# A change to a kernel

A Trainium2 kernel in raw Bass for eight cores. Each change is traced through the code before it is run; then its result is given, and at the end why.

## The inputs

From the reference program:

~~~python
kernel_name = 'mk_seq_postln_d1_jaxref_2048_d8f579'
~~~

The reference program's inputs, by name, type and shape, before any split over the cores:

~~~text
L0_attn_x: float32 [2, 4096, 2048]
L0_attn_wq_down: float32 [1536, 2048]
L0_attn_wq_up: float32 [2048, 1536]
L0_attn_wq_rope: float32 [1024, 1536]
L0_attn_q_norm_w: float32 [1536]
L0_attn_wkv_down: float32 [512, 2048]
L0_attn_kv_norm_w: float32 [512]
L0_attn_wkv_up: float32 [4096, 512]
L0_attn_wk_rope: float32 [64, 2048]
L0_attn_wo: float32 [2048, 2048]
L0_ffn_router_weight: float32 [8, 2048]
L0_ffn_sh_gate: float32 [8192, 2048]
L0_ffn_sh_up: float32 [8192, 2048]
L0_ffn_sh_down: float32 [2048, 8192]
L0_ffn_r_gate: float32 [1024, 2048]
L0_ffn_r_up: float32 [1024, 2048]
L0_ffn_r_down: float32 [2048, 1024]
~~~

## The kernel

This version passes the check below. Parts that the changes do not touch are left out, as marked.

~~~python
import numpy as np
import ml_dtypes
from contextlib import ExitStack
import concourse.bass as bass
import concourse.mybir as mybir
from concourse.bass_utils import run_bass_kernel_spmd
F32 = mybir.dt.float32
BF16 = mybir.dt.bfloat16
AX = mybir.AxisListType.X
AF = mybir.ActivationFunctionType
ALU = mybir.AluOpType
NH, DN, DR, DV = 16, 128, 64, 128
QR, KVR, D = 1536, 512, 2048
S = 4096
TOK = 1024
EPS_RMS, EPS_LN = 1e-6, 1e-5
SCALE = float(1.0 / np.sqrt(DN + DR))
PI = float(np.pi)
LN1E4 = float(np.log(10000.0))
NDC = D // 128
NRC = QR // 128
NKC = KVR // 128
NGI = 72
NGR = NGI // 8
class Sem:
    __slots__ = ("h", "n")
    def __init__(self, nc, st, name):
        self.h = st.enter_context(nc.semaphore(name))
        self.n = 0
    def inc(self, inst, k=1):
        inst.then_inc(self.h, k)
        self.n += k
    def wait(self, eng):
        if self.n:
            eng.wait_ge(self.h, self.n)
class Tokens:
    def __init__(self, nc, st):
        self.nc, self.st = nc, st
        self.held = {}
    def counter(self, name):
        return Sem(self.nc, self.st, name)
    def done(self, sem_, inst, k=1):
        sem_.inc(inst, k)
        return (sem_, sem_.n)
    def need(self, eng, *tokens):
        for tok in tokens:
            if tok is None:
                continue
            key = (id(eng), id(tok[0]))
            if self.held.get(key, 0) < tok[1]:
                self.held[key] = tok[1]
                eng.wait_ge(tok[0].h, tok[1])
def emit_pro(nc, tk, at, PS, kvc, kr, xb, wkd, wqd, wqu, wqr, knw, qnw, pos,
             qspn, qspp):
    ten, vec, sca, gps, syn = nc.tensor, nc.vector, nc.scalar, nc.gpsimd, nc.sync
    need, done = tk.need, tk.done
    NB, NT = S // 512, S // 128
    X = [at(f"X{i}", [128, NDC * 512], BF16, 40 + 16 * i) for i in range(3)]
    WKD = at("WKD", [128, NDC * 576], BF16, 88)
    WQD = at("WQD", [128, 3 * NDC * 512], BF16, 106)
    qcT = at("qcT", [128, NRC * TOK], BF16, 154)
    wbk = at("wbk", [128, KVR], F32, 178)
    wbq = at("wbq", [128, QR], F32, 180)
    cst = [at(f"cst{i}", [128, KVR], BF16, o) for i, o in
           enumerate((186, 187, 203, 204, 205))]
    kt1 = at("kt1", [128, 256], F32, 188)
    kt2 = at("kt2", [128, 256], F32, 189)
    kst = [at(f"kst{i}", [128, 512], BF16, 190 + i) for i in range(2)]
    CT = at("CT", [128, NT * 32], F32, 192)
    ST = at("ST", [128, NT * 32], F32, 196)
    qst = at("qst", [128, QR], BF16, 200)
    smalls = at("smalls", [128, 224], F32, 206)
    kpos, fi, ifa, ifb, ssk, rk = (smalls[:, 32 * k:32 * k + 32]
                                   for k in range(6))
    ssq, rq = smalls[:, 192:200], smalls[:, 200:208]
    ang, tbo, tbf = (at(f"tb{i}", [128, 1024], F32, 154 + 4 * i)
                     for i in range(3))
    tbk = at("tbk", [128, 1024], mybir.dt.int32, 166)
    c_pe, c_act, c_dve, c_pool = (tk.counter(f"p_{e}")
                                  for e in ("pe", "act", "dve", "pool"))
    d_in = [tk.counter(f"d_in{i}") for i in range(3)]
    d_wk = [tk.counter(f"d_wkd{i}") for i in range(4)]
    d_x0 = [tk.counter(f"d_x0{i}") for i in range(4)]
    d_x = [tk.counter(f"d_x{i}") for i in range(3)]
    d_wq = [tk.counter(f"d_wq{i}") for i in range(3)]
    d_ct = [tk.counter(f"d_ct{i}") for i in range(len(cst))]
    d_kt = [tk.counter(f"d_kt{i}") for i in range(2)]
    d_qt = tk.counter("d_qt")
    d_wr = [tk.counter(f"d_wr{i}") for i in range(2)]
    d_wu = [tk.counter(f"d_wu{i}") for i in range(4)]
    d_rt = [tk.counter(f"d_rt{i}") for i in range(8)]
    d_rs = tk.counter("d_rs")
    d_qs = [tk.counter(f"d_qs{i}") for i in range(4)]
    def pe(inst):
        return done(c_pe, inst)
    def act(inst):
        return done(c_act, inst)
    def dve(inst):
        return done(c_dve, inst)
    def pool(inst):
        return done(c_pool, inst)
    def bank(b, a=0, w=512):
        return PS[:, b * 512 + a:b * 512 + a + w]
    pos_in = done(d_in[0], syn.dma_start(kpos, pos), 16)
    wk_in, x0_in, x_in, wq_in = [], [], {}, []
    def load_x(kb, *after):
        need(gps, *after)
        x_in[kb] = done(d_x[kb % 3], gps.dma_start(
            X[kb % 3][:].rearrange("p (c t) -> p c t", c=NDC),
            xb[kb].rearrange("c p t -> p c t")), 16)
    def load_wq(s, *after):
        need(gps, *after)
        wq_in.append(done(d_wq[s], gps.dma_start(
            WQD[:, s * 8192:(s + 1) * 8192].rearrange("p (c r) -> p c r",
                                                      c=NDC),
            wqd[s].rearrange("c p r -> p c r")), 16))
    for c in range(4):
        if c > 1:
            need(gps, x0_in[c - 2])
        wk_in.append(done(d_wk[c], gps.dma_start(
            WKD[:, c * 2304:(c + 1) * 2304].rearrange("p (c r) -> p c r", c=4),
            wkd[4 * c:4 * c + 4].rearrange("c p r -> p c r")), 16))
        x0_in.append(done(d_x0[c], gps.dma_start(
            X[0][:, c * 2048:(c + 1) * 2048].rearrange("p (c t) -> p c t",
                                                       c=4),
            xb[0, 4 * c:4 * c + 4].rearrange("c p t -> p c t")), 16))
    need(syn, x0_in[0])
    wbk_in = done(d_in[1], syn.dma_start(
        wbk[:], knw.partition_broadcast(128)), 16)
    t = pool(gps.iota(fi, [[1, 32]], channel_multiplier=0,
                      allow_small_or_imprecise_dtypes=True))
    need(gps, t)
    for i in range(2):
        zero_in = pool(gps.memset(kst[i][:], 0.0))
    load_x(1, x0_in[2])
    load_x(2, x0_in[3])
    load_wq(0, x_in[1])
    load_wq(1, x_in[2])
    load_wq(2, wq_in[0])
    need(syn, x_in[1])
    wbq_in = done(d_in[2], syn.dma_start(
        wbq[:], qnw.partition_broadcast(128)), 16)
    c_hi = float(np.float32(LN1E4 / 32.0))
    c_lo = LN1E4 / 32.0 - c_hi
    need(vec, t)
    dve(vec.tensor_scalar(ifa, fi, -c_hi, 0.0, ALU.mult, ALU.add))
    t = dve(vec.tensor_scalar(ifb, fi, -c_lo, 0.0, ALU.mult, ALU.add))
    need(vec, t)
    t = dve(vec.tensor_tensor(ifa, ifa, ifb, ALU.add))
    need(sca, t)
    t = act(sca.activation(ifb, ifa, AF.Exp))
    need(vec, t, pos_in)
# ... lines 153 to 184 left out
    free = {}
    x_used = {}
    rotated = [None]
    ct_done, kt_done, qt_done = [None] * len(cst), [None] * 2, None
    def kv_mm(kb, i, dc, b, kb_, ko):
        xs = X[kb % 3][:, dc * 512 + i * 128:dc * 512 + i * 128 + 128]
        ten.matmul(bank(b), xs, WKD[:, dc * 576:dc * 576 + 512],
                   start=(dc == 0), stop=(dc == NDC - 1))
        return ten.matmul(bank(kb_, ko, 64), xs,
                          WKD[:, dc * 576 + 512:dc * 576 + 576],
                          start=(dc == 0), stop=(dc == NDC - 1))
    def scale_of(r, ss, n, after):
        need(vec, after)
        t = dve(vec.tensor_scalar(r, ss, 1.0 / n, EPS_RMS, ALU.mult, ALU.add))
        need(sca, t)
        t = act(sca.activation(r, r, AF.Sqrt))
        need(vec, t)
        return dve(vec.reciprocal(r, r))
    def kv_norm(n, b, t):
# ... lines 204 to 212 left out
        ct_done[s] = done(d_ct[s], syn.dma_start(
            kvc[:].rearrange("p (c t) -> p c t", c=NKC)
            [:, :, n * 128:(n + 1) * 128], cst[s][:], transpose=True), 16)
    def rotate(src, n, cs, sn, t1, t2, dst, after):
        s4 = src.rearrange("p n (h f) -> p n h f", h=2)
        need(vec, after, rotated[0], *tab_in)
        dve(vec.tensor_tensor(
            t1.rearrange("p (n h f) -> p n h f", h=2, f=32), s4, cs, ALU.mult))
# ... lines 221 to 230 left out
        return t, rotated[0]
    def k_rope(kb, src, after, banks):
        s = kb % 2
        need(vec, kt_done[s], zero_in)
        c4 = CT[:, kb * 128:kb * 128 + 128].rearrange("p (n f) -> p n f", f=32)
        s4 = ST[:, kb * 128:kb * 128 + 128].rearrange("p (n f) -> p n f", f=32)
        t, t2 = rotate(
            src, 4, c4.unsqueeze(2).to_broadcast([128, 4, 2, 32]), s4,
            kt1[:], kt2[:],
            kst[s][:].rearrange("p (n f) -> p n f", f=128), after)
        for b in banks:
            free[b] = t
        need(syn, t2)
        kt_done[s] = done(d_kt[s], syn.dma_start(
            kr[:, kb * 512:kb * 512 + 512].rearrange("k (b q) -> k b q", b=4),
            kst[s][:].rearrange("q (b k) -> q b k", b=4), transpose=True), 16)
    def q_slab(kb, s, b):
        need(ten, wq_in[s], free.get(b))
        for dc in range(NDC):
            mm = ten.matmul(
                bank(b), X[kb % 3][:, dc * 512:dc * 512 + 128],
                WQD[:, s * 8192 + dc * 512:s * 8192 + dc * 512 + 512],
                start=(dc == 0), stop=(dc == NDC - 1))
        x_used[kb] = pe(mm)
    def q_norm(kb, b):
        nonlocal qt_done
        src = bank(b, 0, QR)
        need(sca, x_used[kb], qt_done)
        t = act(sca.activation(qst[:], src, AF.Square,
                               accum_out=ssq[:, kb:kb + 1]))
        t = scale_of(rq[:, kb:kb + 1], ssq[:, kb:kb + 1], QR, t)
        need(vec, t, wbq_in)
        t = dve(vec.scalar_tensor_tensor(
            qst[:], src, rq[:, kb:kb + 1], wbq[:], ALU.mult, ALU.mult))
        free[b] = free[b + 1] = free[b + 2] = t
        need(syn, t)
        qt_done = done(d_qt, syn.dma_start(
            qcT[:].rearrange("p (c t) -> p c t", c=NRC)
            [:, :, kb * 128:(kb + 1) * 128], qst[:], transpose=True), 16)
    def q_down(kb):
        for s in range(3):
            q_slab(kb, s, s)
        q_norm(kb, 0)
    for c in range(4):
        need(ten, wk_in[c], x0_in[c])
        for i in range(4):
            for dc in range(4 * c, 4 * c + 4):
                mm = kv_mm(0, i, dc, i, 4 + i, 0)
            if c == 3:
                kv_norm(i, i, pe(mm))
    t = (c_pe, c_pe.n)
    k_rope(0, PS[:, 2048:4096].rearrange("p (n f) -> p n f", f=512)
           [:, :, 0:64], t, (4, 5, 6, 7))
    def kv_tile(kb, i):
        n = kb * 4 + i
        b, kb_ = 3 + n % 2, 5 + kb % 2
        need(ten, x_in[kb], free.get(b), free.get(kb_) if i == 0 else None)
        for dc in range(NDC):
            mm = kv_mm(kb, i, dc, b, kb_, i * 64)
        t = x_used[kb] = pe(mm)
        kv_norm(n, b, t)
        if i == 3:
            k_rope(kb, bank(kb_, 0, 256).rearrange("p (n f) -> p n f", f=64),
                   t, (kb_,))
    for kb in range(1, 3):
        for i in range(4):
            kv_tile(kb, i)
    for s in range(3):
        q_slab(0, s, s)
        q_slab(1, s, 3 + s)
    load_x(3, x_used[0])
    load_x(4, x_used[1])
    q_norm(0, 0)
    q_norm(1, 3)
    q_down(2)
    load_x(5, x_used[2])
    for kb in range(3, NB):
        kv_tile(kb, 0)
        q_down(kb)
        for i in range(1, 4):
            kv_tile(kb, i)
        if kb + 3 < NB:
            load_x(kb + 3, x_used[kb])
    kv_in = [*ct_done, *kt_done]
    WR = [at(f"WR{i}", [128, NRC * 512], BF16, o) for i, o in
          enumerate((72, 40))]
    WU = [at(f"WU{i}", [128, NRC * 512], BF16, o) for i, o in
          enumerate((56, 88, 124, 136))]
    qt1 = at("qt1", [128, 1024], F32, 148)
    qt2 = at("qt2", [128, 1024], F32, 52)
    rst = [at(f"rst{i}", [128, 1024], BF16, 100 + 2 * i) for i in range(8)]
    rT = [at(f"rT{i}", [128, 1024], BF16, o) for i, o in
          enumerate((*range(178, 192, 2), 84))]
    qns = [at(f"qns{i}", [128, 512], BF16, 68 + i) for i in range(4)]
    wr_in, wu_in = [], []
    for i in range(2):
        need(gps, x_used[NB - 3 + i])
        wr_in.append(done(d_wr[i], gps.dma_start(
            WR[i][:].rearrange("p (c r) -> p c r", c=NRC),
            wqr[i].rearrange("c p r -> p c r")), 16))
    for g in range(4):
        need(gps, x_used[NB - 1])
        wu_in.append(done(d_wu[g], gps.dma_start(
            WU[g][:].rearrange("p (c r) -> p c r", c=NRC),
            wqu[g].rearrange("c p r -> p c r")), 16))
    rt_done, qs_done = [], [None] * 4
    need(syn, *kv_in)
    for i in range(8):
        b = i % 2 * 2
        need(ten, free.get(b), free.get(b + 1), qt_done, *wr_in)
        for s in range(2):
            for rc in range(NRC):
                mm = ten.matmul(
                    bank(b + s), qcT[:, rc * TOK + i * 128:
                                     rc * TOK + i * 128 + 128],
                    WR[s][:, rc * 512:rc * 512 + 512],
                    start=(rc == 0), stop=(rc == NRC - 1))
        t = pe(mm)
        c1 = CT[:, i * 128:i * 128 + 32].unsqueeze(1)
        s1 = ST[:, i * 128:i * 128 + 32].unsqueeze(1)
# ... lines 351 to 357 left out
        rt_done.append(done(d_rt[i], syn.dma_start(
            rT[i][:].rearrange("k (b q) -> k b q", b=8),
            rst[i][:].rearrange("q (b k) -> q b k", b=8), transpose=True), 16))
    rope_done = t2
    n = 0
    for h in range(NH):
        for tt in range(2):
            b, u = 4 + n % 4, n % 4
            n += 1
            need(ten, wu_in[h // 4], free.get(b))
            for rc in range(NRC):
                mm = ten.matmul(
                    bank(b), WU[h // 4][:, rc * 512 + h % 4 * 128:
                                        rc * 512 + h % 4 * 128 + 128],
                    qcT[:, rc * TOK + tt * 512:rc * TOK + tt * 512 + 512],
                    start=(rc == 0), stop=(rc == NRC - 1))
            need(sca, pe(mm), qs_done[u])
            free[b] = act(sca.activation(qns[u][:], bank(b), AF.Copy))
            need(syn, free[b])
            qs_done[u] = done(d_qs[u], syn.dma_start(
                qspn[h, :, tt * 512:tt * 512 + 512], qns[u][:]), 16)
            if 4 <= n < 12:
                i = n - 4
# ... lines 381 to 385 left out
    return {"kv": kv_in, "q": [*qs_done, rs_done, rope_done], "bank": free,
            "x": x_used[NB - 1], "qt": qt_done, "rope": rope_done, "rt": rt_done}
def emit_attn(nc, tk, at, PS, kvc, kr, qspn, qspp, wku, msk, OH,
              rdy):
    ten, vec, sca, gps, syn = nc.tensor, nc.vector, nc.scalar, nc.gpsimd, nc.sync
    need, done = tk.need, tk.done
    VH = [at(f"VH{i}", [128, S], BF16, 72 + 8 * i) for i in range(3)]
    NKB = 12
    KB = at("KB", [128, NKB * 512], BF16, 104)
# ... lines 395 to 398 left out
    P = [at(f"P{i}", [128, 1024], BF16, o) for i, o in
         enumerate((*range(96, 104, 2), *range(172, 192, 2)))]
    NP = len(P)
    qn = [at(f"qnC{i}", [128, TOK], BF16, 192 + 2 * i) for i in range(2)]
# ... lines 403 to 412 left out
    idi = at("idi", [128, 128], F32, 207)
    c_pe, c_act, c_dve, c_pool = (tk.counter(f"a_{e}")
                                  for e in ("pe", "act", "dve", "pool"))
    d_msk = tk.counter("d_msk")
    d_q = [tk.counter(f"d_q{i}") for i in range(2)]
    d_wk = [tk.counter(f"d_wk{i}") for i in range(2)]
    d_tp = [tk.counter(f"d_tp{t}") for t in range(9)]
    def pe(inst):
        return done(c_pe, inst)
    def act(inst):
        return done(c_act, inst)
    def dve(inst):
        return done(c_dve, inst)
    def pool(inst):
        return done(c_pool, inst)
    blocks = []
# ... lines 429 to 431 left out
    NB = len(blocks)
# ... lines 433 to 435 left out
    wk_in, wk_used = {}, {}
    q_in, s_end = {}, {}
    k_in, v_in = {}, {}
    bank = rdy["bank"]
    s_free = [max(bank[2 * i], bank[2 * i + 1], key=lambda t: t[1])
              for i in range(3)]
    f_free = [bank[6], bank[7]]
# ... lines 443 to 446 left out
    pt_in = {}
    pv_used = {}
    o_in = {}
    n_blk = [0]
    def load_wk(g):
        need(gps, wk_used.get(g - 2))
        wk_in[g] = done(d_wk[g % 2], gps.dma_start(
            wkg[g % 2][:].rearrange("p (c o) -> p c o", c=NKC),
            wku_r[:, :, g * 512:(g + 1) * 512]), 16)
    def load_q(h):
        u = h % 2
        need(syn, s_end.get(h - 2))
        done(d_q[u], syn.dma_start(qn[u][:], qspn[h]), 16)
        q_in[h] = done(d_q[u], syn.dma_start(qp[u][0:64, :], qspp[h // 2, h % 2 * 64:h % 2 * 64 + 64]), 16)
    def fbank(f):
        return PS[:, 3072 + f * 512:3584 + f * 512]
    def fill_bank():
        f_last[0] = 1 if pv_left[0] else 1 - f_last[0]
        return f_last[0]
    def kslot(h, blk):
        n = (h * 8 + 7 - blk) % NKB
        return KB[:, n * 512:(n + 1) * 512]
    def evict(on_act, dst, src, tok):
        if on_act:
            need(sca, tok)
            return act(sca.activation(dst, src, AF.Copy))
        need(vec, tok)
        return dve(vec.tensor_copy(dst, src))
    def k_job(h, j, on_act=True):
        f = fill_bank()
        g, hh, blk = h // 2, h % 2, 7 - j
# ... lines 478 to 484 left out
        wk_used[g] = pe(mm)
        f_free[f] = evict(on_act, kslot(h, blk), fbank(f), wk_used[g])
        k_in.setdefault(h, {})[on_act] = f_free[f]
    def vslot(g, kc):
        return VH[(2 * g + kc // 16) % 3][:, kc % 16 * 256:kc % 16 * 256 + 256]
    def v_job(g, i, on_act=True):
        f = fill_bank()
        need(ten, f_free[f], wk_in[g])
# ... lines 493 to 499 left out
        wk_used[g] = pe(mm)
        o = i % 8 * 512
        f_free[f] = evict(on_act, VH[(2 * g + i // 8) % 3][:, o:o + 512],
                          fbank(f), wk_used[g])
        v_in.setdefault(g, {})[on_act] = f_free[f]
    def pv_chunk(h, t0, c):
        Pt = PtA if t0 == 1 else PtB
        lo = max(t0, c + 1) - t0
        if c == 0:
            pv_left[0] = 1
            need(ten, f_free[0], *v_in[h // 2].values(),
                 *(pt_in[(h, t)] for t in range(t0, t0 + 4)))
        for kc in range(4 * c, 4 * c + 4):
            mm = ten.matmul(
                fbank(0)[:, lo * 128:512],
                vslot(h // 2, kc)[:, (h % 2) * 128:(h % 2) * 128 + 128],
                Pt[:, kc * 512 + lo * 128:kc * 512 + 512],
                start=(kc == 0), stop=(kc == 4 * t0 + 11))
        pv_used[(h, t0, c)] = pe(mm)
        if c == t0 + 2:
            pv_left[0] = int(t0 == 5)
            o = h * TOK + (t0 - 1) * 128
            f_free[0] = o_in[(h, t0)] = evict(
                False, OH[:, o:o + 512], fbank(0), pv_used[(h, t0, c)])
    def col(a, h, b, e=1):
        o = (h % 2) * NB + b
        return a[:, o:o + e]
# ... lines 527 to 529 left out
    def s_block(h, b):
# ... lines 531 to 535 left out
        B = PS[:, w3 * 1024:w3 * 1024 + w]
# ... lines 537 to 563 left out
    def exp_block(h, b, w3, pr, B, s_in, nm_in):
# ... lines 565 to 567 left out
        need(sca, s_in, nm_in, p_free[pr])
        s_free[w3] = sum_in[(h, b)] = act(sca.activation(
            P[pr][:, 0:w], B, AF.Exp, bias=col(nm, h, b), scale=SCALE,
            accum_out=col(ssum, h, b)))
        bs = cols_of[t]
        if b == bs[-1] and len(bs) > 1:
            fs_in[(h, t)] = act(sca.activation(
                col(fs, h, bs[0], len(bs)), col(nm, h, bs[0], len(bs)),
                AF.Exp, bias=col(nm, h, b), scale=-1.0))
    def finish(h, t):
        bs = cols_of[t]
        o = (h % 2) * 8 + t - 1
        r = rt[:, o:o + 1]
        if len(bs) > 1:
            need(vec, sum_in[(h, bs[-1])], fs_in[(h, t)])
            tt = dve(vec.scalar_tensor_tensor(
                jnk[:, 0:len(bs)], col(fs, h, bs[0], len(bs)), 1.0,
                col(ssum, h, bs[0], len(bs)), ALU.mult, ALU.mult,
                accum_out=tot[:, o:o + 1]))
            need(vec, tt)
            r_in = dve(vec.reciprocal(r, tot[:, o:o + 1]))
        else:
            need(vec, sum_in[(h, bs[0])])
            r_in = dve(vec.reciprocal(r, col(ssum, h, bs[0])))
        for b in bs:
            w = blocks[b][2]
            pr = ring_of[(h, b)]
            need(gps, r_in)
            p_in = pool(gps.tensor_scalar(
                P[pr][:, 0:w], P[pr][:, 0:w], r,
                col(fs, h, b) if len(bs) > 1 else 1.0, ALU.mult, ALU.mult))
            to_turn.append((h, b, pr, p_in))
    def turn_blocks():
        while to_turn:
            h, b, pr, p_in = to_turn[0]
            t, off, w = blocks[b]
            t0 = 1 if t < 5 else 5
            freed = (h - 1, t0, (off + w) // 512 - 1)
            if h > 0 and freed not in pv_used:
                return
            to_turn.pop(0)
            Pt = (PtA if t < 5 else PtB)[:].rearrange("k (c q) -> k c q",
                                                      q=512)
            need(syn, p_in, pv_used.get(freed))
            pt_in[(h, t)] = done(d_tp[t], syn.dma_start(
                Pt[:, off // 128:(off + w) // 128,
                   (t - t0) * 128:(t - t0) * 128 + 128],
                P[pr][:, 0:w].rearrange("q (c k) -> q c k", k=128),
                transpose=True), 16)
            if b == cols_of[t][-1]:
                for i in cols_of[t]:
                    p_free[ring_of[(h, i)]] = pt_in[(h, t)]
                    n_free[ring_of[(h, i)]] = 0
    load_wk(0)
    load_wk(1)
    need(gps, rdy["qt"])
    msk_in = done(d_msk, gps.dma_start(mskb[:], msk), 16)
    t = pool(gps.iota(idi[:], [[1, 128]], channel_multiplier=-1,
                      allow_small_or_imprecise_dtypes=True))
    need(vec, t, rdy["qt"])
    idb_in = dve(vec.tensor_scalar(idb[:], idi[:], 0.0, 1.0, ALU.is_equal,
                                   ALU.mult))
    need(gps, t, rdy["rope"])
    for i in range(2):
        zero_in = pool(gps.memset(qp[i][64:128, :], 0.0))
    need(syn, *rdy["q"])
    load_q(0)
# ... lines 635 to 639 left out
    for h in range(NH):
        jobs = []
        last = h == NH - 1
        if h > 0:
            b0, step, a0 = (2, 1.2, 18) if last else (3.5, 1.55, 16.5)
            jobs += [(b0 + step * c, pv_chunk, (h - 1, 5, c))
                     for c in range(8)]
            jobs += [(a0 + 1.2 * c, pv_chunk, (h - 1, 1, c))
                     for c in range(4)]
        if not last:
            for j, p in enumerate((0, 2, 8, 11, 15.5, 20, 24.5, 28.5)):
                jobs.append((p, k_job, (h + 1, j)))
        if h == 0:
            jobs += [(1 + 2.1 * i, v_job, (0, i))
                     for i in range(16)]
        elif not last:
            g = (h + 1) // 2
            for i in range(8):
# ... lines 658 to 661 left out
        for b in range(NB):
            now = []
            while jobs and jobs[0][0] <= unit:
                now.append(jobs.pop(0))
            now.sort(key=lambda x: x[1] is pv_chunk)
            if now and now[0][1] is not pv_chunk:
                _, fn, a = now.pop(0)
                fn(*a)
            if held:
                exp_block(*held.pop())
            for _, fn, a in now:
                fn(*a)
            held.append(s_block(h, b))
            t, off, w = blocks[b]
            unit += w // 512
            if late and late[0][0] <= h * NB + b:
                finish(*late.pop(0)[1:])
            turn_blocks()
            if b == cols_of[t][-1]:
                late.append((h * NB + b + 2, h, t))
            if b == 3 and h >= 1 and h + 1 < NH:
                load_q(h + 1)
            if b == 8 and h % 2 == 1 and h // 2 + 2 < NH // 2:
                load_wk(h // 2 + 2)
        for _, fn, a in jobs:
            fn(*a)
        if last:
            exp_block(*held.pop())
            for _, *a in late:
                finish(*a)
            turn_blocks()
        if h == NH - 2:
            yield {"kv_used": wk_used[NH // 2 - 1], "s14": s_end[h]}
    for c in range(8):
        pv_chunk(NH - 1, 5, c)
    res = {"pvb": {c: pv_used[(NH - 1, 5, c)] for c in range(8)},
           "ob": o_in[(NH - 1, 5)], "s15": s_end[NH - 1],
           "s_free": s_free, "f_free": f_free}
    yield res
    for c in range(4):
        pv_chunk(NH - 1, 1, c)
    res["pva"] = pv_used[(NH - 1, 1, 3)]
    res["oa"] = o_in[(NH - 1, 1)]
    yield res
def emit_tail(nc, tk, at, PS, xr, wo_, rw, wgu, wdn, out_, OH, attn):
    ten, vec, sca, gps, syn = nc.tensor, nc.vector, nc.scalar, nc.gpsimd, nc.sync
    need, done = tk.need, tk.done
    NT = TOK // 128
    xs = [at(f"xs{i}", [128, D], F32, o) for i, o in
          enumerate((104, 144, 152, 160, 112, 120, 128, 136))]
    x1T = at("x1T", [128, NDC * TOK], BF16, 168)
    W0 = at("W0", [128, 16384], BF16, 0)
    W1 = at("W1", [128, 16384], BF16, 72)
    stg = [at(f"stg{i}", [128, D], BF16, 32 + 4 * i) for i in range(2)]
    rwt = [stg[i][:].bitcast(F32) for i in range(2)]
    gs = [at(f"gs{i}", [128, 512], BF16, 200 + i) for i in range(2)]
    small = at("small", [128, 448], F32, 202.75)
    names = (("stats", 24), ("mv", 2), ("sdv", 1), ("rst", 1), ("nmr", 1),
             ("lg", 8), ("lgh", 8), ("tmk", 8), ("m1", 1), ("m2", 1),
             ("cmb", 1))
    part, o = {}, 0
    for name, k in names:
        part[name] = small[:, o:o + k * NT]
        o += k * NT
    stats, mv, sdv, rst, nmr, lg, lgh, tmk, m1, m2, cmb = (
        part[name] for name, _ in names)
    pg = [PS[:, 2048 + k * 512:2560 + k * 512] for k in range(2)]
    pu = [PS[:, 3072 + k * 512:3584 + k * 512] for k in range(2)]
    pd = [PS[:, k * 512:(k + 1) * 512] for k in range(4)]
    c_pe, c_act, c_dve = (tk.counter(f"c_{e}") for e in ("pe", "act", "dve"))
    d_xs = [tk.counter(f"d_xs{i}") for i in range(2 * NT)]
    d_wo = [tk.counter(f"d_wo{i}") for i in range(4)]
    d_tr = [tk.counter(f"d_tr{i}") for i in range(2)]
    d_gu = [tk.counter(f"d_gu{i}") for i in range(4)]
    d_wd = [tk.counter(f"d_wd{i}") for i in range(4)]
    d_rw = [tk.counter(f"d_rw{i}") for i in range(2)]
    d_out = tk.counter("d_out")
    def pe(inst):
        return done(c_pe, inst)
    def act(inst):
        return done(c_act, inst)
    def dve(inst):
        return done(c_dve, inst)
    def xtile(i, a=0, b=D):
        return xs[i][:, a:b]
    pd_free = [None] * 4
    n_pd = [0]
    def next_pd():
        k = n_pd[0] % 4
        n_pd[0] += 1
        need(ten, pd_free[k])
        return k
    def row_stats(i, db, after):
        need(vec, after)
        return dve(vec.bn_stats(
            stats[:, i * 24 + db * 6:i * 24 + db * 6 + 6],
            xtile(i, db * 512, db * 512 + 512)))
    def row_norm(i, after):
        need(vec, after)
        t = dve(vec.bn_aggr(mv[:, 2 * i:2 * i + 2],
                            stats[:, i * 24:i * 24 + 24]))
# ... lines 763 to 770 left out
        return dve(vec.tensor_scalar(nmr[:, i:i + 1], mv[:, 2 * i:2 * i + 1],
                                     rst[:, i:i + 1], -1.0, ALU.mult, ALU.mult))
    wo_used = [None] * 4
    tr_done = [None] * 2
    x1T_in = [None] * NT
    x1_in = [None] * NT
    x1T3 = x1T[:].rearrange("p (c t) -> p c t", c=NDC)
    def x1_tile(i, after):
        t = row_norm(i, after)
        s = i % 2
        need(vec, tr_done[s])
        t2 = dve(vec.tensor_scalar(stg[s][:], xtile(i), mv[:, 2 * i:2 * i + 1],
                                   rst[:, i:i + 1], ALU.subtract, ALU.mult))
        need(syn, t2)
        tr_done[s] = done(d_tr[s], syn.dma_start(
            x1T3[:, :, i * 128:(i + 1) * 128], stg[s][:], transpose=True), 16)
        x1T_in[i] = tr_done[s]
        need(sca, t, t2)
        x1_in[i] = act(sca.activation(xtile(i), xtile(i), AF.Identity,
                                      bias=nmr[:, i:i + 1],
                                      scale=rst[:, i:i + 1]))
    def wo_slab(db):
        return (W0 if db < 2 else W1)[:, db % 2 * 8192:db % 2 * 8192 + 8192]
    wo_in, xs_in = {}, {}
    def load_wo(db, *after):
        need(gps, *after)
        wo_in[db] = done(d_wo[db], gps.dma_start(
            wo_slab(db).rearrange("p (h c) -> p h c", h=NH),
            wo_[db].rearrange("h p c -> p h c")), 16)
    def load_x(eng, half, i, *after):
        need(eng, *after)
        a, b = half * 1024, half * 1024 + 1024
        xs_in[(i, half)] = done(d_xs[2 * i + half], eng.dma_start(
            xtile(i, a, b), xr[i * 128:(i + 1) * 128, a:b]), 16)
    def project(i, db):
        need(ten, wo_in[db])
        k = next_pd()
        for h in range(NH):
            mm = ten.matmul(
                pd[k], OH[:, h * TOK + i * 128:h * TOK + i * 128 + 128],
                wo_slab(db)[:, h * 512:h * 512 + 512],
                start=(h == 0), stop=(h == NH - 1))
        wo_used[db] = t = pe(mm)
        need(vec, t, xs_in[(i, db // 2)])
        xd = xtile(i, db * 512, db * 512 + 512)
        pd_free[k] = dve(vec.tensor_tensor(xd, xd, pd[k], ALU.add))
        t = row_stats(i, db, pd_free[k])
        if db == 3:
            x1_tile(i, t)
    a = next(attn)
    load_wo(0, a["kv_used"])
    load_x(syn, 0, 4, a["s14"])
    a = next(attn)
    load_x(sca, 0, 5, a["pvb"][0])
    load_x(sca, 0, 6, a["pvb"][2])
    load_x(sca, 0, 7, a["pvb"][4])
    load_x(syn, 0, 0, a["s15"])
    load_x(syn, 0, 1, a["pvb"][6])
    load_wo(1)
    load_wo(2, a["pvb"][7])
    pd_free[0] = pd_free[1] = a["s_free"][0]
    pd_free[2] = pd_free[3] = a["s_free"][1]
    need(ten, a["ob"])
    for db in (0, 1):
        for i in (4, 5, 6, 7):
            project(i, db)
    a = next(attn)
    load_wo(3, a["pva"])
    load_x(syn, 0, 2, a["pva"])
    load_x(syn, 0, 3)
    for i in (4, 5, 6, 7, 0, 1, 2, 3):
        load_x(syn, 1, i)
    pg_free = [a["s_free"][2]] * 2
    pu_free = list(a["f_free"])
    need(ten, a["oa"])
    for db in (0, 1):
        for i in range(4):
            project(i, db)
    for db in (2, 3):
        for i in (4, 5, 6, 7, 0, 1, 2, 3):
            project(i, db)
    gu_in = {}
    gu_used = {}
    wd_in = {}
    wd_used = {}
    def gu(gi):
        s = gi % 4
        return W0[:, s * 4096:(s + 1) * 4096]
    def wd(u):
        s = u % 4
        return W1[:, s * 4096:(s + 1) * 4096]
    def load_gu(gi):
        need(gps, wo_used[1] if gi < 4 else gu_used[gi - 4])
        gu_in[gi] = done(d_gu[gi % 4], gps.dma_start(gu(gi), wgu[gi]), 16)
    def load_wd(u):
        need(gps, wo_used[2] if u < 2 else wo_used[3] if u < 4
             else wd_used[u - 4])
        wd_in[u] = done(d_wd[u % 4], gps.dma_start(wd(u), wdn[u]), 16)
    for gi in range(4):
        load_gu(gi)
    for u in range(4):
        load_wd(u)
    n_step = [0]
    gs_free = [None] * 2
    h_in = {}
    h_used = [None] * 2
    def gate_up(gi, tt):
        w = n_step[0] % 2
        n_step[0] += 1
        need(ten, gu_in[gi], *x1T_in[tt * 4:tt * 4 + 4])
        wt = gu(gi)
        toks = []
        for half, (bank_, free) in enumerate(((pg[w], pg_free),
                                              (pu[w], pu_free))):
            need(ten, free[w])
            for dc in range(NDC):
                mm = ten.matmul(
                    bank_, wt[:, half * 2048 + dc * 128:
                                 half * 2048 + dc * 128 + 128],
                    x1T[:, dc * TOK + tt * 512:dc * TOK + tt * 512 + 512],
                    start=(dc == 0), stop=(dc == NDC - 1))
            toks.append(pe(mm))
        gu_used[gi] = toks[1]
        need(sca, toks[0], gs_free[w])
        pg_free[w] = act(sca.activation(gs[w][:], pg[w], AF.Silu))
        b, ic = (gi // 8) % 2, gi % 8
        if ic == 0:
            need(vec, h_used[b])
        need(vec, toks[1], pg_free[w])
        o = b * 8192 + ic * TOK + tt * 512
        pu_free[w] = dve(vec.tensor_tensor(OH[:, o:o + 512], gs[w][:],
                                           pu[w], ALU.mult))
        gs_free[w] = pu_free[w]
        h_in[(gi // 8, tt)] = pu_free[w]
    def down_block(g, i, db):
        b = g % 2
        k = next_pd()
        need(ten, wd_in[g * 4 + db], h_in[(g, i // 4)])
        wt = wd(g * 4 + db)
        for ic in range(8):
            o = b * 8192 + ic * TOK + i * 128
            mm = ten.matmul(pd[k], OH[:, o:o + 128],
                            wt[:, ic * 512:ic * 512 + 512],
                            start=(ic == 0), stop=(ic == 7))
        t = pe(mm)
        wd_used[g * 4 + db] = t
        h_used[b] = t
        need(vec, t, x1_in[i])
        xd = xtile(i, db * 512, db * 512 + 512)
        if g < NGR - 1:
            pd_free[k] = dve(vec.tensor_tensor(xd, xd, pd[k], ALU.add))
        else:
            pd_free[k] = dve(vec.scalar_tensor_tensor(
                xd, pd[k], cmb[:, i:i + 1], xd, ALU.mult, ALU.add))
        return pd_free[k]
    def down(g):
        for db in range(4):
            for i in range(NT):
                down_block(g, i, db)
            load_wd((g + 1) * 4 + db)
    rw_used = [None] * 2
    rw_in = [None] * 2
    N_LG = 128
    def load_rw(r):
        if r >= 16:
            return
        e, half = r // 2, r % 2
        need(syn, rw_used[half], tr_done[half])
        src = rw[e:e + 1, half * 1024:half * 1024 + 1024]
        rw_in[half] = done(d_rw[half], syn.dma_start(
            rwt[half], src.partition_broadcast(128)), 16)
    def logits_part(n):
        r, i = n // 8, n % 8
        e, half = r // 2, r % 2
        q = i * 8 + e
        need(vec, rw_in[half], x1_in[i])
        dst = (lgh if half == 0 else lg)[:, q:q + 1]
        jk = PS[:, (n % 2) * 1024:(n % 2) * 1024 + 1024]
        need(vec, pd_free[2 * (n % 2)], pd_free[2 * (n % 2) + 1])
        t = dve(vec.scalar_tensor_tensor(
            jk, xtile(i, half * 1024, half * 1024 + 1024), 1.0, rwt[half],
            ALU.mult, ALU.mult, accum_out=dst))
        pd_free[2 * (n % 2)] = pd_free[2 * (n % 2) + 1] = t
        rw_used[half] = t
        if i == 7:
            load_rw(r + 2)
    def comb():
# ... lines 958 to 973 left out
        need(sca, t)
        t = act(sca.activation(m2, m2, AF.Exp))
        need(vec, t)
        t = dve(vec.tensor_scalar(m1, m2, 1.0, 0.0, ALU.add, ALU.add))
        need(vec, t)
        t = dve(vec.reciprocal(m1, m1))
        need(vec, t)
        t = dve(vec.tensor_tensor(m2, m2, m1, ALU.mult))
        need(vec, t)
        cmb_in = dve(vec.tensor_tensor(cmb, m1, m2, ALU.add))
        need(vec, cmb_in)
    steps = [(gi, tt) for tt in (1, 0) for gi in range(4)]
    steps += [(gi, tt) for gi in range(4, NGI) for tt in (1, 0)]
    n_lg = 0
    for gi, tt in steps:
        gate_up(gi, tt)
        if tt == 0 and gi + 4 < NGI:
            load_gu(gi + 4)
        if (gi, tt) == (1, 0):
            load_rw(0)
            load_rw(1)
        for _ in range(5 if gi >= 4 else 0):
            if n_lg < N_LG:
                logits_part(n_lg)
                n_lg += 1
        if (gi, tt) == (15, 0):
            while n_lg < N_LG:
                logits_part(n_lg)
                n_lg += 1
            comb()
            down(0)
        if tt == 1 and gi >= 16 and gi % 8 == 0:
            down(gi // 8 - 1)
    g = NGR - 1
    for i in range(NT):
        for db in range(4):
            t = row_stats(i, db, down_block(g, i, db))
        t = row_norm(i, t)
        need(sca, t)
        t = act(sca.activation(xtile(i), xtile(i), AF.Identity,
# ... lines 1014 to 1018 left out
def build_nc():
    nc = bass.Bass("TRN2", target_bir_lowering=False)
    def din(name, shape):
        return nc.dram_tensor(name, shape, F32, kind="ExternalInput").ap()
# ... lines 1023 to 1025 left out
    wqr = din("wqr", [2, NRC, 128, 512])
    qnw = din("qnw", [1, QR])
    wkd = din("wkd", [NDC, 128, KVR + DR])
    knw = din("knw", [1, KVR])
    wku = din("wku", [KVR, NH * 256])
    xr = din("xr", [TOK, D])
    wo_ = din("wo", [4, NH, 128, 512])
    rw = din("rw", [8, D])
    wgu = din("wgu", [NGI, 128, 2 * NDC * 128])
# ... lines 1035 to 1037 left out
    out_ = nc.dram_tensor("out", [TOK, D], F32, kind="ExternalOutput").ap()
    qspn = nc.dram_tensor("qspn", [NH, 128, TOK], BF16, kind="Internal").ap()
    qspp = nc.dram_tensor("qspp", [NH // 2, 128, TOK], BF16,
                          kind="Internal").ap()
    st = ExitStack()
    with st:
        base0 = -(-nc.sbuf_base // 32) * 32
        def at(name, shape, dt, kb):
            return nc.alloc_sbuf_tensor_at(name, shape, dt,
                                           offset=base0 + int(kb * 1024))
        PS = st.enter_context(nc.psum_tensor("PS", [128, 4096], F32))
        kvc = at("kvc", [128, NKC * S], BF16, 0)
        kr = at("kr", [128, S], BF16, 32)
        OH = at("OH", [128, NH * TOK], BF16, 40)
        tk = Tokens(nc, st)
        rdy = emit_pro(nc, tk, at, PS, kvc, kr, xb, wkd, wqd, wqu, wqr, knw,
                       qnw, pos, qspn, qspp)
        attn = emit_attn(nc, tk, at, PS, kvc, kr, qspn, qspp, wku, msk, OH,
                         rdy)
        emit_tail(nc, tk, at, PS, xr, wo_, rw, wgu, wdn, out_, OH, attn)
    return nc
def _halves(n):
    p = np.concatenate([np.arange(0, 64, 2), np.arange(1, 64, 2)])
    return np.concatenate([h * 64 + p for h in range(n)])
def _wku_perm():
    idx = []
    for g in range(NH // 2):
        h0, h1 = 2 * g, 2 * g + 1
        idx += [np.arange(h0 * 256, h0 * 256 + 128),
                np.arange(h1 * 256, h1 * 256 + 128),
                np.arange(h0 * 256 + 128, h0 * 256 + 256),
                np.arange(h1 * 256 + 128, h1 * 256 + 256)]
    return np.concatenate(idx)
def _gate_up(gate, up):
    def blocks(w):
        n = w.shape[0] // 128
        return w.reshape(n, 128, NDC, 128).transpose(0, 3, 2, 1)
    return np.stack([blocks(gate), blocks(up)], axis=2)
def _slabs(w, n):
    o, i = w.shape
    return np.ascontiguousarray(
        w.T.reshape(i // 128, 128, n, o // n).transpose(2, 0, 1, 3))
def kernel(**inp):
# ... lines 1081 to 1086 left out
    wdn = wdn.reshape(4, 512, NGR, 8, 128).transpose(2, 0, 4, 3, 1)
    wo = f32("attn_wo").reshape(4, 512, NH, 128).transpose(0, 2, 3, 1)
    wkd = np.concatenate([f32("attn_wkv_down"),
                          f32("attn_wk_rope")[_halves(1)]])
    shared = {
        "wqd": _slabs(f32("attn_wq_down"), 3),
        "wqu": _slabs(f32("attn_wq_up"), 4),
        "wqr": _slabs(f32("attn_wq_rope")[_halves(NH)], 2),
        "qnw": f32("attn_q_norm_w").reshape(1, QR),
        "wkd": _slabs(wkd, 1)[0],
        "knw": f32("attn_kv_norm_w").reshape(1, KVR),
# ... lines 1098 to 1105 left out
    for core in range(8):
# ... lines 1107 to 1124 left out
    res = run_bass_kernel_spmd(nc, in_maps, core_ids=list(range(8)))
    full = np.zeros((2, S, D), dtype=np.float32)
    for core in range(8):
# ... lines 1128 to 1131 left out
~~~

## The check

Each version is built for the chip and then run in the instruction-level simulator with its race detector on. The run must end, and the outputs must be finite and agree with the reference within bounds. A version can fail by a data race, a semaphore race, a deadlock, NaN or inf, wrong values, a read of memory that it has not written, or a refusal by the build. The simulator fills memory that was never written with NaN and refuses most reads of bytes that still belong to an earlier tile.

## Change 1, to the kernel above

~~~diff
--- before.py
+++ after.py
@@ -68,7 +68,8 @@
     kst = [at(f"kst{i}", [128, 512], BF16, 190 + i) for i in range(2)]
     CT = at("CT", [128, NT * 32], F32, 192)
     ST = at("ST", [128, NT * 32], F32, 196)
-    qst = at("qst", [128, QR], BF16, 200)
+    qsts = {0: at("qst", [128, QR], BF16, 200),
+            1: kvc[:, 2048:2048 + QR], 2: kvc[:, S + 2048:S + 2048 + QR]}
     smalls = at("smalls", [128, 224], F32, 206)
     kpos, fi, ifa, ifb, ssk, rk = (smalls[:, 32 * k:32 * k + 32]
                                    for k in range(6))
@@ -114,6 +115,11 @@
             WQD[:, s * 8192:(s + 1) * 8192].rearrange("p (c r) -> p c r",
                                                       c=NDC),
             wqd[s].rearrange("c p r -> p c r")), 16))
+    t = pool(gps.iota(fi, [[1, 32]], channel_multiplier=0,
+                      allow_small_or_imprecise_dtypes=True))
+    need(gps, t)
+    for i in range(2):
+        zero_in = pool(gps.memset(kst[i][:], 0.0))
     for c in range(4):
         if c > 1:
             need(gps, x0_in[c - 2])
@@ -127,11 +133,6 @@
     need(syn, x0_in[0])
     wbk_in = done(d_in[1], syn.dma_start(
         wbk[:], knw.partition_broadcast(128)), 16)
-    t = pool(gps.iota(fi, [[1, 32]], channel_multiplier=0,
-                      allow_small_or_imprecise_dtypes=True))
-    need(gps, t)
-    for i in range(2):
-        zero_in = pool(gps.memset(kst[i][:], 0.0))
     load_x(1, x0_in[2])
     load_x(2, x0_in[3])
     load_wq(0, x_in[1])
@@ -255,7 +256,8 @@
     def q_norm(kb, b):
         nonlocal qt_done
         src = bank(b, 0, QR)
-        need(sca, x_used[kb], qt_done)
+        qst = qsts.get(kb, qsts[0])
+        need(sca, x_used[kb], qt_done if kb > 2 else None)
         t = act(sca.activation(qst[:], src, AF.Square,
                                accum_out=ssq[:, kb:kb + 1]))
         t = scale_of(rq[:, kb:kb + 1], ssq[:, kb:kb + 1], QR, t)
@@ -299,11 +301,11 @@
         q_slab(0, s, s)
         q_slab(1, s, 3 + s)
     load_x(3, x_used[0])
-    load_x(4, x_used[1])
+    load_x(4, x_used[1], x_in[3])
     q_norm(0, 0)
     q_norm(1, 3)
     q_down(2)
-    load_x(5, x_used[2])
+    load_x(5, x_used[2], x_in[4])
     for kb in range(3, NB):
         kv_tile(kb, 0)
         q_down(kb)
@@ -681,6 +683,9 @@
                 late.append((h * NB + b + 2, h, t))
             if b == 3 and h >= 1 and h + 1 < NH:
                 load_q(h + 1)
+            if last and b in (5, 8, 11, 14):
+                yield {"kv_used": wk_used[NH // 2 - 1], "s14": s_end[h - 1],
+                       "pt14": pt_in[(h - 1, 1)]}
             if b == 8 and h % 2 == 1 and h // 2 + 2 < NH // 2:
                 load_wk(h // 2 + 2)
         for _, fn, a in jobs:
@@ -690,13 +695,13 @@
             for _, *a in late:
                 finish(*a)
             turn_blocks()
-        if h == NH - 2:
-            yield {"kv_used": wk_used[NH // 2 - 1], "s14": s_end[h]}
+    res = {"s15": s_end[NH - 1], "s_free": s_free, "f_free": f_free,
+           "o14": o_in[(NH - 2, 1)]}
+    yield res
     for c in range(8):
         pv_chunk(NH - 1, 5, c)
-    res = {"pvb": {c: pv_used[(NH - 1, 5, c)] for c in range(8)},
-           "ob": o_in[(NH - 1, 5)], "s15": s_end[NH - 1],
-           "s_free": s_free, "f_free": f_free}
+    res["pvb"] = {c: pv_used[(NH - 1, 5, c)] for c in range(8)}
+    res["ob"] = o_in[(NH - 1, 5)]
     yield res
     for c in range(4):
         pv_chunk(NH - 1, 1, c)
@@ -708,7 +713,7 @@
     need, done = tk.need, tk.done
     NT = TOK // 128
     xs = [at(f"xs{i}", [128, D], F32, o) for i, o in
-          enumerate((104, 144, 152, 160, 112, 120, 128, 136))]
+          enumerate((136, 144, 152, 160, 112, 104, 120, 128))]
     x1T = at("x1T", [128, NDC * TOK], BF16, 168)
     W0 = at("W0", [128, 16384], BF16, 0)
     W1 = at("W1", [128, 16384], BF16, 72)
@@ -730,7 +735,7 @@
     pd = [PS[:, k * 512:(k + 1) * 512] for k in range(4)]
     c_pe, c_act, c_dve = (tk.counter(f"c_{e}") for e in ("pe", "act", "dve"))
     d_xs = [tk.counter(f"d_xs{i}") for i in range(2 * NT)]
-    d_wo = [tk.counter(f"d_wo{i}") for i in range(4)]
+    d_wo = [tk.counter(f"d_wo{i}") for i in range(5)]
     d_tr = [tk.counter(f"d_tr{i}") for i in range(2)]
     d_gu = [tk.counter(f"d_gu{i}") for i in range(4)]
     d_wd = [tk.counter(f"d_wd{i}") for i in range(4)]
@@ -792,24 +797,25 @@
     def wo_slab(db):
         return (W0 if db < 2 else W1)[:, db % 2 * 8192:db % 2 * 8192 + 8192]
     wo_in, xs_in = {}, {}
-    def load_wo(db, *after):
+    def load_wo(db, *after, h0=0, h1=NH, sem_=None):
         need(gps, *after)
-        wo_in[db] = done(d_wo[db], gps.dma_start(
-            wo_slab(db).rearrange("p (h c) -> p h c", h=NH),
-            wo_[db].rearrange("h p c -> p h c")), 16)
+        wo_in[db] = done(sem_ or d_wo[db], gps.dma_start(
+            wo_slab(db)[:, h0 * 512:h1 * 512].rearrange(
+                "p (h c) -> p h c", c=512),
+            wo_[db, h0:h1].rearrange("h p c -> p h c")), 16)
     def load_x(eng, half, i, *after):
         need(eng, *after)
         a, b = half * 1024, half * 1024 + 1024
         xs_in[(i, half)] = done(d_xs[2 * i + half], eng.dma_start(
             xtile(i, a, b), xr[i * 128:(i + 1) * 128, a:b]), 16)
-    def project(i, db):
-        need(ten, wo_in[db])
-        k = next_pd()
-        for h in range(NH):
+    def project_heads(i, db, k, heads):
+        for h in heads:
             mm = ten.matmul(
                 pd[k], OH[:, h * TOK + i * 128:h * TOK + i * 128 + 128],
                 wo_slab(db)[:, h * 512:h * 512 + 512],
                 start=(h == 0), stop=(h == NH - 1))
+        return mm
+    def add_rows(i, db, k, mm):
         wo_used[db] = t = pe(mm)
         need(vec, t, xs_in[(i, db // 2)])
         xd = xtile(i, db * 512, db * 512 + 512)
@@ -817,36 +823,49 @@
         t = row_stats(i, db, pd_free[k])
         if db == 3:
             x1_tile(i, t)
+    def project(i, db):
+        k = next_pd()
+        add_rows(i, db, k, project_heads(i, db, k, range(NH)))
+    for n in range(4):
+        a = next(attn)
+        load_wo(0, a["kv_used"], h0=2 * n, h1=2 * n + 2)
+    half_in = wo_in[0]
     a = next(attn)
-    load_wo(0, a["kv_used"])
-    load_x(syn, 0, 4, a["s14"])
-    a = next(attn)
-    load_x(sca, 0, 5, a["pvb"][0])
-    load_x(sca, 0, 6, a["pvb"][2])
-    load_x(sca, 0, 7, a["pvb"][4])
-    load_x(syn, 0, 0, a["s15"])
-    load_x(syn, 0, 1, a["pvb"][6])
-    load_wo(1)
-    load_wo(2, a["pvb"][7])
+    load_wo(0, h0=8, sem_=d_wo[4])
+    load_x(sca, 0, 4, a["s15"])
+    load_x(sca, 0, 5)
     pd_free[0] = pd_free[1] = a["s_free"][0]
     pd_free[2] = pd_free[3] = a["s_free"][1]
-    need(ten, a["ob"])
-    for db in (0, 1):
-        for i in (4, 5, 6, 7):
-            project(i, db)
+    need(ten, a["o14"], half_in)
+    first = [(i, next_pd()) for i in (4, 5, 6, 7)]
+    for i, k in first:
+        project_heads(i, 0, k, range(8))
     a = next(attn)
-    load_wo(3, a["pva"])
-    load_x(syn, 0, 2, a["pva"])
-    load_x(syn, 0, 3)
+    load_x(sca, 0, 6, a["pvb"][0])
+    load_x(sca, 0, 7, a["pvb"][2])
+    load_x(sca, 0, 0, a["pvb"][4])
+    load_x(sca, 0, 1, a["pvb"][6])
+    load_wo(1)
+    need(ten, a["ob"], wo_in[0])
+    for i, k in first:
+        add_rows(i, 0, k, project_heads(i, 0, k, range(8, NH)))
+    a = next(attn)
+    load_wo(2, a["pva"])
+    load_wo(3)
+    load_x(sca, 0, 2, a["pva"])
+    load_x(sca, 0, 3)
     for i in (4, 5, 6, 7, 0, 1, 2, 3):
         load_x(syn, 1, i)
     pg_free = [a["s_free"][2]] * 2
     pu_free = list(a["f_free"])
     need(ten, a["oa"])
-    for db in (0, 1):
-        for i in range(4):
-            project(i, db)
+    for i in range(4):
+        project(i, 0)
+    need(ten, wo_in[1])
+    for i in (4, 5, 6, 7, 0, 1, 2, 3):
+        project(i, 1)
     for db in (2, 3):
+        need(ten, wo_in[db])
         for i in (4, 5, 6, 7, 0, 1, 2, 3):
             project(i, db)
     gu_in = {}
@@ -868,8 +887,6 @@
         wd_in[u] = done(d_wd[u % 4], gps.dma_start(wd(u), wdn[u]), 16)
     for gi in range(4):
         load_gu(gi)
-    for u in range(4):
-        load_wd(u)
     n_step = [0]
     gs_free = [None] * 2
     h_in = {}
@@ -989,10 +1006,12 @@
         gate_up(gi, tt)
         if tt == 0 and gi + 4 < NGI:
             load_gu(gi + 4)
-        if (gi, tt) == (1, 0):
+        if tt == 0 and gi < 4:
+            load_wd(gi)
+        if (gi, tt) == (0, 0):
             load_rw(0)
             load_rw(1)
-        for _ in range(5 if gi >= 4 else 0):
+        for _ in range(5 if tt == 0 and gi > 0 or gi >= 4 else 0):
             if n_lg < N_LG:
                 logits_part(n_lg)
                 n_lg += 1
~~~

### Trace

1. Hunks in the diff's order.
- `qst` becomes `qsts`: kb 1 and 2 stage in `kvc` columns 2048:3584 and 6144:7680.
- The pool `iota(fi)` and the two `kst` memsets move ahead of the first loads on gps.
- `q_norm` waits on `d_qt` only for kb > 2.
- `load_x(4)` and `load_x(5)` gain a wait on the previous X load.
- The last head gets four yields (b = 5, 8, 11, 14). The head-14 yield goes and one `res` yield is added before `pv_chunk(15, 5, *)`.
- `xs` offsets become xs0=136, xs1=144, xs2=152, xs3=160, xs4=112, xs5=104, xs6=120, xs7=128 KiB.
- `d_wo` has 5 semaphores and `load_wo` takes head ranges.
- `project` splits into `project_heads` and `add_rows`, using pd banks 0-3.
- Half-0 x loads move from syn to sca; the `wo` loads and projections are reordered.
- `load_wd`, `load_rw` and `logits_part` are issued at other steps.

2. Staging in `kvc`. Columns 2048:3584 are chunk 0, tokens 2048 to 3583, so tiles n=16 to 27; 6144:7680 is the same token range of chunk 1. The first `kv_norm` transpose to land there is n=16, in kb=4. Does the q transpose finish reading first? In kb=3, `q_norm(3)` executes `need(sca, x_used[kb], qt_done if kb > 2 else None)` with `d_qt` at 48. The `act` Sqrt in `scale_of` of a later `kv_norm` sits behind that wait on sca, then vec waits for it. The lines of `kv_norm` are partly left out, but its `ct_done` transpose depends on that normalised tile. Ordered, on the printed lines.

3. `d_qt` with three transposes in flight: the counts reach 16, 32, 48, and no instruction waits for 16 or 32. The Trainium skill's DMA page warns that two DMAs sharing a semaphore can fill each other's count; 48 requires all three complete, so that hazard does not arise. Slot 0 (200 KiB) is rewritten only by kb=3, after 48.

4. Pool move. `t` is the iota token, and neither the loop over c nor `load_x`/`load_wq` assigns `t`, so the later `need(vec, t)` still names it. `fi` is `smalls[:, 32:64]`, while the pos DMA writes 0:32, so they are disjoint. `x_in[3]` and `x_in[4]` exist when `load_x(4, ...)` and `load_x(5, ...)` name them.

5. Yields against `next`. Tile t has 512·t keys and P holds 1024 columns, so at least 1+1+2+2+3+3+4+4 = 20 blocks; b=14 is reached. Yields: 4 + 1 + 1 + 1 = 7. Tail calls to `next(attn)`: 4, then 1, 1, 1 = 7. They match.
Does `pt_in[(14, 1)]` exist at b=5 of head 15? `late` is appended with `h * NB + b + 2`; even if tile 1 is the last block, it is finished at b=1 of head 15. `turn_blocks` then needs `pv_used` of head 13, filled while head 14 runs. The key exists.

6. `load_wo(0, ..., h0=2n, h1=2n+2)`, n=0..3: 1024 columns each, columns 0:4096 of W0 (0 to 8 KiB), over `kvc`. The wait is `wk_used[7]`; the last k and v jobs of group 7 are emitted during head 14, so PE has finished with kvc. `d_wo[0]` goes 16, 32, 48, 64, and `half_in` is 64, waited for by ten. Heads 8..15 use `d_wo[4]`, 16, waited for before the second part. Both weights are covered.

7. First half projections. Tiles 4..7 take pd 0..3 with `pd_free` from `s_free[0]` and `s_free[1]`. Each bank holds one open group, `start` at h=0 and `stop` at h=15; the intervening `pv_chunk(15, 5, *)` writes `fbank(0)`, bank 6. OH of heads 0..7 is covered by `a["o14"]`, a later vec token. No bank is shared.

8. Half-0 x loads, all on sca. From the code: KB is at 104 with 12 KiB (104 to 116); head 15 occupies slots (120 + 7 - blk) % 12 = 0..7, 104 to 112. xs4 half 0 is 112 to 116 and xs5 half 0 is 104 to 108, both behind `a["s15"]`. The others wait on `pvb[0]`, `[2]`, `[4]`, `[6]` and `pva`. The Pt offsets are in left-out lines, but these waits fit PtB at 120 to 152 with 4 KiB per chunk.

9. Half-1 x loads. The context lines are
`for i in (4, 5, 6, 7, 0, 1, 2, 3):` / `load_x(syn, 1, i)`
with an empty `*after`. Which wait on syn protects them? Before, `load_x(syn, 0, 2, a["pva"])` put the `pva` wait on syn ahead of them. After, it reads `load_x(sca, 0, 2, a["pva"])`, so `need` places the wait on sca. The removed syn waits are s14, s15, `pvb[6]` and `pva`; none returns on syn.

10. What else has syn waited for? The printed syn waits after head 14 are in `load_q` and `turn_blocks`: `need(syn, p_in, pv_used.get(freed))`, where for head 15 `freed` is `(14, t0, ...)`. Those cover PV of head 14. `p_in` of head 15 covers its softmax and so its S matmuls. Nothing covers `pv_chunk(15, 5, c)` or `pv_chunk(15, 1, c)`; these need `pt_in[(15, t)]`, the completion of transposes that syn has just issued. The later syn wait, `need(syn, t2)` in `x1_tile`, arises at db=3, after the eight loads in emission order.

11. Do the bytes overlap? PtA is 16 chunks of 512 bf16 columns (16 KiB) and PtB is 32 (32 KiB). Live around them are kvc/kr/OH 0 to 72, VH 72 to 96, P 96 to 104, KB 104 to 116, P 172 to 192, qn 192 to 196 and `idi` at 207. 48 KiB fit only inside 116 to 172. The half-1 regions are 4 KiB at 116, 108, 124, 132, 140, 148, 156 and 164. For xs6 that is 124 to 128: any placement of PtA and PtB in those 56 KiB covers 124 to 128, so this one is always inside. It is Pt data that PE still has to read.

12. Timing. Syn issues the last transposes of head 15 and then, with no wait, the loads onto the same memory. The Trainium skill's DMA page says that two DMAs on the same queue are not ordered in their writes and that only the completion semaphore orders them. So the loads also conflict with the transposes writing Pt, besides PE's reads of head 15. The sca waits order nothing on syn.

13. Remaining places. `load_wo(2, a["pva"])` and `load_wo(3)` sit on gps behind `pva`, over VH and P. `load_wd(0..3)` is issued at (gi, 0), gi 0..3, before `down(0)` at gi=15. `load_rw` at (0, 0) waits for `tr_done`, and logits begin at (1, 0) with `rw_in` present. `logits_part` waits for `pd_free` of both banks it uses. These close.

14. Weighing. One fault stands: the eight half-1 loads on syn lost their order after the PV matmuls of head 15. No chain from PE's `pva` to syn exists on any schedule. The same race could corrupt outputs, but the detector should meet the unordered access first. Forecast: a data race in SBUF between `load_x(syn, 1, i)` and the Pt buffers (PE reads or transpose writes).

Verdict before the run: it fails with a data race (chance of passing: 4 in 100).

### Result

The version failed with a data race.

~~~text
RaceCondition: Single-core race (core 0)
WRITE(xs6_3137) without proper synchronization with prior op READ(PtB_3153) which is PE instruction #5553, but this WRITE is only synchronized with PE instructions through #5520. The current op is SDMA packets on HWDGE queue of SP (qSPDynamicHW) engines 0,1,2,3,4,5,6,7,8,9,10,11,12,13,14,15 (#453 on engine 0).
Prior Instruction I-12022 :  PE Matmult out=[dt.float32@PS_set+3072:[[4096, 128], [1, 512]]] in=[dt.bfloat16@PtB_3153_set:[[16384, 128], [1, 512]], dt.bfloat16@VH2_3149_set+128:[[4096, 128], [1, 128]]] start_tensor_calc=True stop_tensor_calc=False tile_size=(128, 128) tile_position=(0, 0) 
Current Instruction I-12149 :  SP DMACopy out=[dt.float32@xs6_3137_set+1024:[[2048, 128], [1, 1024]]] in=[dt.float32@xr_set+1573888:[[2048, 128], [1, 1024]]] queue=qSPDynamicHW mode=Copy oob_is_err=True cce_op=AluOpType.bypass single_packet=False ant_dge_precooked=True  update:S[d_xs13]+=16
~~~

## Trying a fix

Step 9 found this fault: the write of `xs6` from column 1024 is `load_x(syn, 1, 6)`, ordered behind PE only through #5520. The `PtB` read, #5553, is the `kc=0` matmul of `pv_chunk(15, 5, 0)`. The eight loads need `a["pva"]` on syn.

~~~diff
--- before.py
+++ after.py
@@ -856,5 +856,5 @@
     load_x(sca, 0, 3)
     for i in (4, 5, 6, 7, 0, 1, 2, 3):
-        load_x(syn, 1, i)
+        load_x(syn, 1, i, a["pva"])
     pg_free = [a["s_free"][2]] * 2
     pu_free = list(a["f_free"])
~~~

The wait on `a["pva"]` puts the eight loads behind the last PV matmul of head 15, which itself follows both Pt transposes and PE's reads of KB and Pt. `need` emits it once, since syn then holds that count. Syn has already issued every transpose that PE needs, so no cycle appears. The remaining risk is a later fault in the moved `load_wd`, `load_rw` or logits steps; their printed waits close. Chance of passing: 90 in 100.

The patched version passed the check.

The passing run confirms that the missing SP wait was the fault; it was not run on a chip. The patch cures it and keeps the moved loads. The cause's "The eight loads need" is too wide: `xs5`'s second half, 108 to 112 KiB, lies in KB, which by step 10 head 15's softmax already covers. The patch makes that load wait as well. "Every transpose that PE needs" holds up to `pva`; those that `x1_tile` issues come later.

## Why change 1 failed

`need` issues a wait on the engine it is given, and by the Trainium skill's overview engines synchronize only through semaphores; both decide the case. In the first kernel the `load_x(syn, 0, 2, a["pva"])` in front of the loop protected these loads.

A chip would be at risk: x rows could replace probabilities before PE reads them (not run).

The trace in hindsight. The forecast was right. Step 9 decided it, and steps 10 and 11 carried it to the tile that the message names.

Step 3 is false in "Slot 0 (200 KiB) is rewritten only by kb=3": `qsts.get(kb, qsts[0])` gives slot 0 to kb 3 through 7, each behind the previous `qt_done`.

Step 10 is false in naming `load_q` among the waits "after head 14": by `h + 1 < NH` its last call, `load_q(15)`, is made in head 14.

Step 8 is wrong in its guess, "PtB at 120 to 152", although the waits would fit that place too. The reported read is the first 1 KiB of `PtB`, and the write covers 124 to 128 KiB, so `PtB` starts above 123. A start of 124 likely holds, and the `pvb` waits fit it. Steps 8 and 11 reasoned about left-out offsets; step 2 leaned on the left-out part of `kv_norm`, step 5 on the left-out block table.

The patched version passes with the other changes in place, which settles those doubts for the simulator only.

To carry over. When a DMA moves from one issuing engine to another, list the waits that leave the old engine with it, and check, for every later instruction on that engine, that the waits that remain still order it after the earlier accesses that conflict with its own.
